# A change to a kernel

A Trainium2 kernel in raw Bass. Each change is traced through the code before it is run; then its result is given, and at the end why.

## The inputs

From the reference program:

~~~python
kernel_name = 'mk_flamingo_gated_d1_seqx_r4_db9ae3'
~~~

The reference program's inputs, by name, type and shape:

~~~text
x: float32 [16, 256, 256]
ctx_1024: float32 [16, 77, 256]
fside_Bx16xSxS2_0: float32 [16, 16, 256, 77]
fside_SxS2_0: float32 [256, 77]
mask_BxS2_bf0: bool [16, 77]
g_xattn: float32 [1]
g_ffn: float32 [1]
L0_xattn_Wq: float32 [256, 256]
L0_xattn_bq: float32 [256]
L0_xattn_Wk: float32 [256, 256]
L0_xattn_bk: float32 [256]
L0_xattn_Wv: float32 [256, 256]
L0_xattn_bv: float32 [256]
L0_xattn_Wo: float32 [256, 256]
L0_xattn_bo: float32 [256]
L0_ffn_shared_up: float32 [2, 128, 256]
L0_ffn_shared_down: float32 [2, 256, 128]
L0_ffn_routed_up: float32 [16, 128, 256]
L0_ffn_routed_down: float32 [16, 256, 128]
L0_ffn_router_w: float32 [16, 256]
~~~

## The kernel

This version passes the check below. Parts that the changes do not touch are left out, as marked.

~~~python
from contextlib import ExitStack
from itertools import product
import concourse.bass as bass
from concourse import mybir
F32 = mybir.dt.float32
U8 = mybir.dt.uint8
U32 = mybir.dt.uint32
I32 = mybir.dt.int32
ALU = mybir.AluOpType
ACT = mybir.ActivationFunctionType
X = mybir.AxisListType.X
B, T, E = 16, 256, 256
H, D, S = 16, 16, 77
N_SHARED, N_ROUTED, TOP_K, HID = 2, 16, 4, 128
# ... lines 15 to 17 left out
P = 128
TOK = 512
G = B * T // TOK
TILES = TOK // P
BPG = TOK // T
C = E // P
HPC = H // C
QN = 4
RG = P // QN
QH = H // QN
QW = QH * S
KB_W = 2 * S
ROW_GROUPS = 4
RS = 3
HEADS = [HPC * c + 2 * g + h for g in range(QN) for c in range(C) for h in range(2)]
HALF = HPC * S
HCH = -(-HALF // P)
HSP = HCH * P
# ... lines 36 to 42 stand in the diff
DUMMY = [N_ROUTED * c for c in CAP]
BLOCKS = [((b - a) * TOK * TOP_K + N_ROUTED * (P - 1)) // P for a, b in SEGS]
PAIRS = [-(-n // 2) for n in BLOCKS]
FIRST_PAIR = [sum(PAIRS[:s]) for s in range(len(SEGS))]
NPAIR = sum(PAIRS)
SEG_PAIR = [s for s in range(len(SEGS)) for _ in range(PAIRS[s])]
MAXJ = max(b - a for a, b in SEGS) * TILES
ROW = 258
YROWS = TOP_K + 1
LIST_STEP = 8
PAD_PARTS = 4
XG, YR, CR = 10, 5, 4
# ... lines 55 to 58 left out
VB = 2
V_PIECES = []
for _h in range(HPC):
    _r = _h * S
    while _r < (_h + 1) * S:
        _k = _r // P
        _n = min((_h + 1) * S, (_k + 1) * P) - _r
        V_PIECES.append((_h, _r - _h * S, _n, _k, _r % P))
        _r += _n
ROUTER_STEPS = 24
# ... lines 69 to 261 stand in the diff
    pairs = [(q,) for q in range(NPAIR)]
    if step == "DOWN" and engine != "PE":
        return [(q,) for (q,) in pairs if q % 2 == TAKES_Y[engine]]
    if step in ("RIN", "TURN", "STAGE", "UP", "DOWN", "SPREAD"):
        return pairs
    if step == "DU":
        return [(e,) for e in range(N_ROUTED)]
    if step == "DW":
        return list(product(range(N_ROUTED), range(BPG)))
# ... lines 271 to 292 left out
    for step, idx in ORDER["PE"]:
# ... lines 294 to 309 left out
def block_program(nc, x, ctxT, mask, attn_mask, g_x, g_f, wkvT, wqoT, bqk, bo, bv, wffn, wr, ident_c, tri_c, const_c,
                  ones_c, pad, out):
    with ExitStack() as es:
        def sb(name, shape, dt=F32):
            return es.enter_context(nc.sbuf_tensor(name, shape, dt))
        def sem(name):
            return es.enter_context(nc.semaphore(name))
        def sems(name, k):
            return [sem(f"{name}{i}") for i in range(k)]
# ... lines 319 to 340 left out
        xrow = sb("xrow", [P, 2, TILES, TOP_K, ROW])
# ... lines 342 to 404 left out
        bank_full, bank_free = sems("bank_full", NBANK), sems("bank_free", NBANK)
        bias_in, bv_in, am_in, ident_in, consts_in, ctx_in, kv_in, qo_in, small_in, ctx_rest_in, rt_in = (sem(s) for s in (
            "bias_in", "bv_in", "am_in", "ident_in", "consts_in", "ctx_in", "kv_in", "qo_in", "small_in", "ctx_rest_in",
            "rt_in"))
        ws_in, wr_in = sem("ws_in"), sem("wr_in")
        k_stored, ones_in = sems("k_stored", len(KW)), sem("ones_in")
        v_stored = sems("v_stored", VB)
        k_zeroed, v_zeroed, rows_zeroed, half_made = (sem(s) for s in (
            "k_zeroed", "v_zeroed", "rows_zeroed", "half_made"))
        tan_done, tbo_done = sem("tan_done"), sem("tbo_done")
        x_loaded, mask_loaded, mask_neg, mask_ready = (sem(s) for s in (
            "x_loaded", "mask_loaded", "mask_neg", "mask_ready"))
        ln_stats, ln_aggr = sems("ln_stats", 2), sems("ln_aggr", 2)
        ln_var, ln_rstd = sems("ln_var", 2), sems("ln_rstd", 2)
# ... lines 419 to 426 stand in the diff
        xg_in, y_out = sems("xg_in", XG), sems("y_out", XG)
        staged, y_act, y_dve = sem("staged"), sem("y_act"), sem("y_dve")
        x1_stored = sems("x1_stored", 2)
        c_in, c_out = sems("c_in", CR), sems("c_out", CR)
        c_part, c_sum = sem("c_part"), sem("c_sum")
        gated, out_stored = sem("gated"), sem("out_stored")
# ... lines 433 to 435 left out
        mask_v = mask.rearrange("(g b) s -> g (b s)", b=BPG)
        def bc_mid(ap, k):
            return ap.unsqueeze(1).to_broadcast([ap.shape[0], k, ap.shape[1]])
# ... lines 439 to 462 left out
        def _(sp):
# ... lines 464 to 482 left out
            def key_blocks(b):
                r = b % 2
                if b < 2:
                    sp.wait_ge(k_zeroed, 1)
                    for m in range(C):
                        wait_free(sp, ("K", (0, m)))
                else:
                    wait_full(sp, ("S", ((b - 2) // BPG, 2 * (b % BPG) + 1, QN - 1)))
# ... lines 491 to 493 left out
                for h8 in range(HPC):
                    rows = slice(D * h8, D * h8 + D)
# ... lines 496 to 500 left out
                    sp.dma_start(k_blk[rows, r, :, S * h:S * h + S], src).then_inc(kblk_loaded[r], 16)
            def value_blocks(b):
# ... lines 503 to 505 left out
                else:
                    wait_full(sp, ("PV", ((b - 2) // BPG, 2 * (b % BPG) + 1)))
                sp.wait_ge(v_stored[i % VB], 16 * (i // VB + 1))
                v_b = v_scr[i][:, j * E:(j + 1) * E].rearrange("s (c d) -> s c d", c=C)
                for h8, s0, rows, k, p0 in V_PIECES:
                    sp.dma_start(v_blk[p0:p0 + rows, r, :, k, D * h8:D * h8 + D],
                                 v_b[s0:s0 + rows, :, D * h8:D * h8 + D]).then_inc(vblk_loaded[r], 16)
            def load_experts(part):
                if part == 0:
                    sp.dma_start(w_ffn[:, 0:N_SHARED, :].rearrange("p a n -> p (a n)"), wffn[:, 0:N_SHARED * 512])\
                        .then_inc(ws_in, 16)
# ... lines 517 to 522 stand in the diff
                    wait_free(sp, ("W", (n, j)))
                sp.dma_start(x1_v[s][n - SEGS[s][0]][:, :, TOP_K, :], x_res[:, n % 2, :, :]).then_inc(x1_stored[n % 2], 16)
            def store_table(s):
# ... lines 526 to 541 left out
            def rows_in(q):
                s, r = SEG_PAIR[q], q % XG
                if q == FIRST_PAIR[s]:
                    sp.wait_ge(tab_in, 16 * (s + 1))
                    sp.wait_ge(pads_out, 16 * (len(SEGS) + N_ROUTED * (s + 1)))
                    for k in range(2):
                        sp.wait_ge(rows_out[k], 16 * TILES * TOP_K * len(range(k, SEGS[s][1], 2)))
# ... lines 549 to 599 left out
            for step, idx in ORDER["SP"]:
# ... lines 601 to 612 left out
                elif step == "MASKIN" and idx[0]:
                    load_mask(*idx)
                elif step == "KOUT":
                    store_keys(*idx)
                elif step == "VOUT":
                    store_values(*idx)
                elif step == "KB":
                    key_blocks(*idx)
                elif step == "VB":
# ... lines 622 to 627 stand in the diff
                    store_table(*idx)
                elif step == "PADS":
                    pad_lists(*idx)
                elif step == "TABLE":
                    load_table(*idx)
                elif step == "RIN":
                    rows_in(*idx)
                elif step == "FETCH":
# ... lines 636 to 644 left out
        def _(act):
# ... lines 646 to 655 left out
            def take_xt(n, c):
                u = ("XT", (n, c))
                wait_full(act, u)
                nc.scalar.activation(xq_t[:, c, :], bank(u)[:, :], ACT.Copy).then_inc(bank_free[BANK[u]], 1)
# ... lines 660 to 664 left out
            def exps(n, t, c):
                act.wait_ge(max_done, 2 * (TILES * n + t) + c + 1)
                r = (TILES * n + t) % RS
                for h in range(HPC):
                    s = scr[:, r, c, S * h:S * h + S]
                    last = nc.scalar.activation(s, s, ACT.Exp, bias=nmx[:, r, HPC * c + h:HPC * c + h + 1])
                last.then_inc(exp_done, 1)
            def take_pt(n, t, i):
                u = ("PT", (n, t, i))
                k = min(4, NCH - 4 * i)
                wait_full(act, u)
                nc.scalar.activation(p_t[:, t % 2, 4 * i:4 * i + k, :].rearrange("p k n -> p (k n)"),
                                     bank(u)[:, 0:k * P], ACT.Copy).then_inc(bank_free[BANK[u]], 1)
            def take_ot(n, j):
                u = ("OT", (n, j))
# ... lines 680 to 691 stand in the diff
                nc.scalar.activation(x2_t[:, :, T * j:T * j + T], bank(u)[:, :].rearrange("p (c n) -> p c n", c=C),
                                     ACT.Copy).then_inc(bank_free[BANK[u]], 1)
            def router_exp(n):
                act.wait_ge(r_shifted, n + 1)
                nc.scalar.activation(r_exp[:, :, :], r_exp[:, :, :], ACT.Exp).then_inc(r_exped, 1)
            def take_u(n, i):
                u = ("U", (n, i))
# ... lines 699 to 704 left out
            def take_turned(q):
                u = ("TURN", (q,))
                wait_full(act, u)
                nc.scalar.activation(x_t[:, q % 2, :], bank(u)[:, :], ACT.Copy).then_inc(bank_free[BANK[u]], 1)
# ... lines 709 to 712 left out
            def take_y(q):
# ... lines 714 to 717 left out
                for b in range(2):
                    last = nc.scalar.activation(y_sb[:, q % YR, b, :], bank(u)[:, b * E:(b + 1) * E], ACT.Copy,
                                                scale=xg[:, q % XG, b, E + 1:E + 2])
                last.then_inc(bank_free[BANK[u]], 1)
            act.wait_ge(bias_in, 16)
            for step, idx in ORDER["ACT"]:
# ... lines 724 to 727 left out
                elif step == "Q":
# ... lines 729 to 732 left out
                elif step == "EXP":
                    exps(*idx)
                elif step == "PT":
# ... lines 736 to 743 stand in the diff
                    router_exp(*idx)
                elif step == "U":
                    take_u(*idx)
                elif step == "DU":
                    gelu_all(*idx)
                elif step == "TURN":
                    take_turned(*idx)
                elif step == "UP":
# ... lines 752 to 755 left out
        def _(dve):
# ... lines 757 to 759 left out
            def take_v(i):
# ... lines 761 to 763 left out
                if i >= VB:
                    dve.wait_ge(v_stored[i % VB], 16 * (i // VB))
                wait_full(dve, u)
                nc.vector.tensor_tensor(v_st[0:S, i % VB, :].rearrange("p (j n) -> p j n", j=2),
                                        bank(u)[0:S, :].rearrange("p (j n) -> p j n", j=2),
                                        bc_mid(bv_b[0:S, :], 2), ALU.add).then_inc(bank_free[BANK[u]], 1)
# ... lines 770 to 838 left out
            def residual(n, j):
                u = ("O", (n, j))
                rows = x_res[:, n % 2, 2 * j:2 * j + 2, :]
# ... lines 842 to 866 left out
            def pick_experts(n):
# ... lines 868 to 905 left out
                rows = xrow[:, n % 2, :, :, :].rearrange("p t k w -> p (t k) w")
# ... lines 907 to 993 left out
            def shared_out(n, j):
                u = ("W", (n, j))
                rows = x_res[:, n % 2, 2 * j:2 * j + 2, :]
# ... lines 997 to 1000 left out
            def gated_out(e, j):
# ... lines 1002 to 1006 left out
                for t in (2 * j, 2 * j + 1):
                    rows = x_res[:, (G - 1) % 2, t, :]
                    last = nc.vector.scalar_tensor_tensor(out=rows, in0=bank(u)[:, (t % 2) * E:(t % 2 + 1) * E],
# ... lines 1010 to 1012 left out
            def stage(q):
# ... lines 1014 to 1021 left out
                for b in range(2):
                    e = experts[2 * ((q - FIRST_PAIR[s]) % LIST_STEP) + b]
                    last = nc.vector.tensor_copy(w_up[:, q % 2, b, :],
                                                 w_ffn[:, bass.ds(e, 1), 0:2 * P].rearrange("p a n -> p (a n)"))
                last.then_inc(staged, 1)
            def take_y(q):
# ... lines 1028 to 1031 left out
                for b in range(2):
                    last = nc.vector.tensor_scalar(y_sb[:, q % YR, b, :], bank(u)[:, b * E:(b + 1) * E],
# ... lines 1034 to 1046 left out
            for step, idx in ORDER["DVE"]:
# ... lines 1048 to 1085 left out
                elif step == "SUM":
                    add_up(*idx)
        @block.gpsimd
        def _(pool):
            bound = nc.gpsimd.alloc_register("bound")
            def root(k, done, t0, t1):
                pool.wait_ge(ln_var[k], done)
                nc.gpsimd.tensor_tensor(rstd[:, k, t0:t1], ve[:, k, t0:t1], neg_half[:, t0:t1], ALU.pow)\
                    .then_inc(ln_rstd[k], 1)
# ... lines 1095 to 1101 stand in the diff
                        xrow[:, n % 2, t, k, :], None).then_inc(rows_out[n % 2], 16)
            def spread(q):
                s, u = SEG_PAIR[q], ("DOWN", (q,))
# ... lines 1105 to 1113 left out
            nc.gpsimd.memset(xrow[:, :, :, :, E:ROW], 0.0).then_inc(rows_zeroed, 1)
# ... lines 1115 to 1126 left out
        def _(pe):
# ... lines 1128 to 1173 left out
            def scores(n, t, i):
# ... lines 1175 to 1183 left out
                for c in range(C):
                    for g in groups:
                        u, rows = ("S", (n, t, g)), slice(RG * g, RG * g + RG)
# ... lines 1187 to 1372 left out
def kernel(x, ctx_1024, fside_Bx16xSxS2_0, fside_SxS2_0, mask_BxS2_bf0, g_xattn, g_ffn, L0_xattn_Wq, L0_xattn_bq,
# ... lines 1374 to 1389 left out
    rows = [np.arange(N_ROUTED)] + [np.arange(N_ROUTED) * cap for cap in CAP] + [np.arange(MAXJ) * P]
# ... lines 1391 to 1421 left out
~~~

## The check

Each version is built for the chip and then run in the instruction-level simulator with its race detector on. The run must end, and the outputs must be finite and agree with the reference within bounds. A version can fail by a data race, a semaphore race, a deadlock, NaN or inf, wrong values, a read of memory that it has not written, or a refusal by the build. The simulator fills memory that was never written with NaN and refuses most reads of bytes that still belong to an earlier tile.

## Change 1, to the kernel above

~~~diff
--- before.py
+++ after.py
@@ -36,7 +36,7 @@
 NCH = C * HCH
 VW = P + HPC
 CTX = B * S
-SEGS = ((0, 5), (5, 7))
+SEGS = ((0, 4), (4, 7))
 ROUTED = SEGS[-1][1]
 SEG_OF = [s for s, (a, b) in enumerate(SEGS) for _ in range(a, b)]
 CAP = [(b - a) * TOK + P for a, b in SEGS]
@@ -69,193 +69,193 @@
 TABLE_STEPS = 18
 DUE = {
     "PE": {
-        "K": (859, 999, 2180, 2394, 3655, 5281,),
-        "V": (1139, 1414, 1933, 2534, 3416, 3891, 5774, 5947,),
-        "XT": (1312, 1356, 3328, 3372, 6164, 6208, 12049, 12093, 16148, 16192, 20024, 20068, 23900, 23944, 30456,
-            31597,),
-        "Q": (1587, 1760, 4534, 4751, 8956, 9129, 12962, 13179, 17091, 17482, 20967, 21358, 24843, 25234, 32490,
-            33125,),
-        "S": (2106, 2125, 2143, 2162, 2320, 2339, 2357, 2376, 2707, 2726, 2744, 2763, 5207, 5226, 5244, 5263, 5700,
-            5719, 5737, 5756, 6418, 6437, 6455, 6474, 7067, 7086, 7104, 7123, 7776, 7795, 7813, 7832, 10082, 10101,
-            10119, 10138, 10434, 10453, 10471, 10490, 10764, 10783, 10801, 10820, 11354, 11373, 11391, 11410, 14172,
-            14191, 14209, 14228, 14716, 14735, 14753, 14772, 15021, 15040, 15058, 15077, 15547, 15566, 15584, 15603,
-            18048, 18067, 18085, 18104, 18592, 18611, 18629, 18648, 18897, 18916, 18934, 18953, 19423, 19442, 19460,
-            19479, 21924, 21943, 21961, 21980, 22468, 22487, 22505, 22524, 22773, 22792, 22810, 22829, 23299, 23318,
-            23336, 23355, 26041, 26060, 26078, 26097, 26350, 26369, 26387, 26406, 26604, 26623, 26641, 26660, 27196,
-            27215, 27233, 27252, 34479, 34498, 34516, 34535, 37173, 37192, 37210, 37229, 39278, 39297, 39315, 39334,
-            39568, 39587, 39605, 39624,),
-        "PT": (3084, 3128, 3172, 3272, 3589, 3633, 5097, 5141, 5185, 6120, 6256, 6300, 6727, 6897, 6941, 7591, 7635,
-            7679, 7701, 8129, 8173, 9972, 10016, 10060, 11011, 11055, 11099, 11242, 11663, 11707, 11888, 13698,
-            13915, 13937, 14025, 14069, 14790, 14946, 14990, 15503, 15621, 15665, 16350, 17655, 17916, 17938, 17982,
-            18026, 18666, 18822, 18866, 19379, 19497, 19541, 20226, 21531, 21792, 21814, 21858, 21902, 22542, 22698,
-            22742, 23255, 23373, 23417, 24102, 25407, 25668, 25690, 25734, 25778, 26851, 26895, 26939, 27084, 27505,
-            27549, 27703, 28721, 28765, 28787, 29062, 34457, 35420, 36649, 36693, 39524, 39914, 40973, 42276, 42507,
-            42897, 43704, 44526, 44570,),
-        "PV": (4064, 4299, 5421, 6492, 7356, 7850, 9737, 10199, 11428, 12510, 14246, 14481, 15268, 15792, 18122,
-            18357, 19144, 19668, 21998, 22233, 23020, 23544, 25806, 26115, 27270, 28269, 33760, 35185, 38409, 41678,
-            43381, 44752,),
-        "OT": (4707, 6853, 8211, 10593, 13135, 14898, 16236, 18774, 20112, 22650, 23988, 26487, 30412, 35556, 42096,
-            45174,),
-        "O": (4924, 7183, 8439, 10838, 13352, 15095, 16574, 18971, 20450, 22847, 24326, 26678, 30962, 35780, 42551,
-            45357,),
-        "X2": (5656, 8085, 9347, 11932, 13981, 16027, 17699, 19903, 21575, 23779, 25451, 27592, 32446, 36422, 43337,
-            46077,),
-        "R": (8259, 12158, 16394, 20270, 24146, 27917, 36721, 46943,),
-        "RK": (9302, 12917, 17264, 21140, 25016, 28676, 37593,),
-        "U": (8612, 8784, 12338, 12745, 16747, 16919, 20623, 20795, 24499, 24671, 28097, 28504, 38644, 39352, 47395,
-            48219,),
-        "W": (9391, 9564, 13525, 13742, 17309, 17743, 21185, 21619, 25061, 25495, 29417, 31641, 40995, 42724, 48853,
-            49658,),
-        "DU": (50293, 52196, 53841, 54014, 54535, 54708, 55229, 55402, 55923, 56096, 56617, 56790, 57311, 57484,
-            58005, 58178,),
-        "DW": (50928, 51477, 52736, 53380, 54187, 54274, 54361, 54448, 54881, 54968, 55055, 55142, 55575, 55662,
-            55749, 55836, 56269, 56356, 56443, 56530, 56963, 57050, 57137, 57224, 57657, 57744, 57831, 57918, 58351,
-            58438, 58525, 58612,),
-        "TURN": (28892, 29015, 29290, 29334, 30324, 30368, 30874, 30918, 31509, 31553, 32358, 32402, 33037, 33081,
-            33672, 33716, 34369, 34413, 35097, 35141, 35692, 35736, 36561, 36605, 37085, 37129, 37638, 38039, 38365,
-            39190, 39234, 39826, 39870, 40389, 40885, 40929, 41260, 41913, 41957, 42232, 42919, 43616, 43660, 44482,
-            44592, 45218, 45622, 45666, 45897, 46033, 46855, 46899, 47307, 47351, 48131, 48175, 48765, 48809, 49570,
-            49614, 50205, 50249, 50840, 50884, 51389, 51433, 52108, 52152, 52648, 52692, 53292, 53336,),
-        "UP": (29106, 29198, 29950, 30042, 30500, 30592, 31135, 31227, 31814, 31906, 32663, 32755, 33298, 33390,
-            33995, 34087, 34553, 34645, 35464, 35600, 36143, 36235, 36901, 36993, 37501, 37947, 38083, 38816, 38908,
-            39642, 39734, 40205, 40297, 40793, 41168, 41494, 41586, 42140, 42415, 43153, 43245, 44108, 44200, 44660,
-            45082, 45530, 45805, 45941, 46311, 46403, 47123, 47215, 47757, 47849, 48391, 48483, 49026, 49118, 49831,
-            49923, 50466, 50558, 51015, 51107, 51564, 51656, 52369, 52461, 52918, 53010, 53467, 53559,),
-        "DOWN": (29590, 29855, 30134, 30229, 30684, 30779, 31319, 31414, 31998, 32263, 32847, 32942, 33482, 33577,
-            34179, 34274, 34737, 35002, 35953, 36048, 36327, 36466, 37311, 37406, 37682, 38175, 38270, 39000, 39095,
-            40015, 40110, 40433, 40528, 41304, 41399, 42001, 42320, 42963, 43058, 43748, 43843, 44292, 44387, 44987,
-            45262, 45710, 46121, 46216, 46495, 46760, 47567, 47662, 47941, 48036, 48575, 48670, 49210, 49475, 50015,
-            50110, 50650, 50745, 51199, 51294, 51748, 52013, 52553, 52823, 53102, 53197, 53651, 53746,),
+        "K": (859, 999, 1933, 2147, 2534, 3734,),
+        "V": (1139, 1414, 2361, 3383, 3874, 5264, 5790, 6007,),
+        "XT": (1312, 1356, 3295, 3339, 6246, 6290, 11601, 11645, 16290, 16334, 20118, 20162, 26617, 26661, 31257,
+            31577,),
+        "Q": (1587, 1760, 4517, 4734, 7355, 7572, 12086, 12483, 16661, 16878, 20806, 21152, 26980, 27153, 33197,
+            33682,),
+        "S": (2073, 2092, 2110, 2129, 2287, 2306, 2324, 2343, 2674, 2693, 2711, 2730, 5190, 5209, 5227, 5246, 5716,
+            5735, 5753, 5772, 7046, 7065, 7083, 7102, 7969, 7988, 8006, 8025, 8771, 8790, 8808, 8827, 9235, 9254,
+            9272, 9291, 9922, 9941, 9959, 9978, 10479, 10498, 10516, 10535, 11733, 11752, 11770, 11789, 14019, 14038,
+            14056, 14075, 14328, 14347, 14365, 14384, 14701, 14720, 14738, 14757, 15291, 15310, 15328, 15347, 18201,
+            18220, 18238, 18257, 18510, 18529, 18547, 18566, 18887, 18906, 18924, 18943, 19477, 19496, 19514, 19533,
+            21563, 21582, 21600, 21619, 22284, 22303, 22321, 22340, 22668, 22687, 22705, 22724, 23407, 23426, 23444,
+            23463, 28744, 28763, 28781, 28800, 29321, 29340, 29358, 29377, 32528, 32547, 32565, 32584, 34463, 34482,
+            34500, 34519, 36057, 36076, 36094, 36113, 36685, 36704, 36722, 36741, 37306, 37325, 37343, 37362, 39460,
+            39479, 39497, 39516,),
+        "PT": (3051, 3095, 3139, 3239, 3556, 3600, 5080, 5124, 5168, 5963, 6180, 6224, 6586, 6767, 6811, 7925, 8215,
+            8259, 9338, 9596, 9640, 9860, 10231, 10275, 10423, 10832, 10876, 11036, 11362, 11579, 11689, 12829,
+            12873, 13563, 13607, 13997, 14948, 14992, 15036, 15179, 15600, 15644, 15825, 16378, 16422, 17631, 17675,
+            17763, 19134, 19178, 19222, 19365, 19830, 20096, 20629, 20673, 21325, 21519, 22218, 22262, 22624, 22821,
+            22865, 23319, 23481, 23525, 23732, 24253, 24297, 26016, 28505, 28722, 29484, 30049, 30093, 31213, 32102,
+            32506, 33638, 33855, 33899, 35220, 35529, 35709, 37262, 37413, 37457, 38640, 38729, 38773, 40022, 40613,
+            40701, 40767, 42269, 42313,),
+        "PV": (4047, 4282, 5437, 6351, 7120, 8536, 9996, 10553, 11127, 11807, 13112, 14093, 15365, 16055, 17224,
+            18275, 19551, 20394, 21637, 22389, 23084, 24018, 24491, 28862, 30890, 32690, 34629, 36131, 38177, 39225,
+            41436, 42474,),
+        "OT": (4690, 6707, 9018, 11080, 12439, 14454, 16834, 18640, 20762, 22777, 24815, 29277, 33109, 36553, 39798,
+            42896,),
+        "O": (4907, 6873, 9388, 11406, 12656, 14775, 17051, 18961, 20979, 22911, 25583, 29528, 33370, 36824, 40066,
+            43079,),
+        "X2": (5672, 7528, 10788, 12042, 13519, 15685, 17719, 19786, 23363, 23680, 26573, 30292, 34324, 37571, 42038,
+            43928,),
+        "R": (7745, 12259, 15875, 19916, 23838, 30523, 37902, 44468,),
+        "RK": (8491, 13067, 16616, 20717, 24770, 31488, 38684,),
+        "U": (8043, 8281, 12895, 13347, 16444, 17459, 20222, 21347, 24319, 25844, 31621, 34152, 39053, 39534, 44923,
+            45652,),
+        "W": (8845, 9062, 13651, 13824, 17855, 18028, 21872, 22045, 27788, 28549, 35047, 35264, 40811, 43663, 46286,
+            47091,),
+        "DU": (47726, 50319, 52225, 53588, 54217, 54390, 54911, 55084, 55605, 55778, 56299, 56472, 56993, 57166,
+            57687, 57860,),
+        "DW": (49054, 49957, 50818, 51136, 52765, 53270, 53948, 54130, 54563, 54650, 54737, 54824, 55257, 55344,
+            55431, 55518, 55951, 56038, 56125, 56212, 56645, 56732, 56819, 56906, 57339, 57426, 57513, 57600, 58033,
+            58120, 58207, 58294,),
+        "TURN": (24726, 24859, 24995, 25756, 25800, 26339, 26797, 26841, 27700, 27744, 28818, 29189, 29233, 29888,
+            31125, 31169, 31533, 32602, 32646, 33153, 33921, 34959, 35003, 35573, 35731, 36597, 36641, 37707, 37751,
+            38596, 38795, 39934, 39978, 40657, 40723, 41763, 41902, 42430, 42940, 43344, 43388, 43619, 43972, 44835,
+            44879, 45564, 45608, 46198, 46242, 47003, 47047, 47638, 47682, 48178, 48409, 48453, 48966, 49010, 49590,
+            49634, 50044, 50275, 50774, 51092, 51410, 51454, 52137, 52181, 52677, 52721, 53226, 53544,),
+        "UP": (24903, 25039, 25491, 26155, 26247, 26705, 27326, 27418, 27961, 28053, 29097, 29796, 30431, 30798,
+            31396, 31918, 32010, 32925, 33017, 34060, 34537, 35437, 35617, 35965, 36461, 37479, 37615, 38412, 38504,
+            39706, 39842, 40429, 40521, 41344, 41671, 41946, 42177, 42804, 43252, 43527, 43836, 44376, 44743, 45190,
+            45282, 45824, 45916, 46459, 46551, 47264, 47356, 47899, 47991, 48317, 48592, 48684, 49141, 49233, 49773,
+            49865, 50183, 50682, 51000, 51318, 51593, 51685, 52398, 52490, 52947, 53039, 53452, 53856,),
+        "DOWN": (25131, 25396, 26060, 26383, 26478, 26885, 27510, 27605, 28145, 28410, 29701, 30336, 30703, 31301,
+            31823, 32146, 32241, 33543, 33965, 34368, 34864, 35775, 35870, 36366, 36997, 37807, 38082, 38863, 38958,
+            40239, 40334, 40984, 41079, 41807, 42082, 42335, 42709, 42984, 43432, 44016, 44111, 44648, 45095, 45374,
+            45469, 46008, 46103, 46643, 46738, 47448, 47543, 48083, 48222, 48497, 48776, 48871, 49325, 49678, 50088,
+            50492, 50587, 50905, 51223, 51498, 51777, 52042, 52582, 52852, 53131, 53357, 53761, 54035,),
     },
     "ACT": {
-        "K": (1027, 1167, 4226, 4286, 4845, 5449,),
-        "XT": (1384, 1434, 3918, 4176, 6304, 8251, 12185, 12443, 16404, 16662, 20280, 20538, 24156, 24414, 30560,
-            31695,),
-        "Q": (1788, 1961, 4735, 4952, 9182, 9472, 13331, 13391, 17580, 17895, 21456, 21771, 25332, 25647, 32710,
-            33326,),
-        "EXP": (2456, 2792, 3000, 3355, 3619, 3968, 5832, 6040, 6445, 6653, 6917, 7266, 7474, 7829, 8498, 8726,
-            10432, 10818, 11026, 11381, 11672, 12235, 12757, 13451, 14522, 14730, 15138, 15346, 16096, 16454, 16788,
-            17244, 18398, 18606, 19014, 19222, 19808, 20330, 20664, 21120, 22274, 22482, 22890, 23098, 23684, 24206,
-            24540, 24996, 26402, 26660, 26868, 27223, 27487, 28000, 28284, 28680, 34945, 35480, 39096, 39631, 40555,
-            41390, 42133, 43073,),
-        "PT": (3208, 3264, 3320, 3563, 3827, 3883, 5169, 5225, 5281, 6248, 6354, 6410, 6861, 7175, 7231, 7682, 7738,
-            7794, 8351, 8407, 8463, 10044, 10100, 10156, 11234, 11290, 11346, 11589, 11880, 12150, 12493, 13787,
-            14164, 14199, 14255, 14311, 14938, 15044, 15100, 15575, 15693, 15749, 16732, 17955, 18011, 18046, 18102,
-            18158, 18814, 18920, 18976, 19451, 19569, 19625, 20608, 21831, 21887, 21922, 21978, 22034, 22690, 22796,
-            22852, 23327, 23445, 23501, 24484, 25707, 25763, 25798, 25854, 25910, 27076, 27132, 27188, 27431, 27909,
-            27965, 28228, 29073, 29186, 29603, 29659, 34555, 36060, 36827, 36883, 40161, 40217, 41090, 42661, 42717,
-            42981, 43866, 44652, 44708,),
-        "OT": (4795, 7125, 8301, 10768, 13281, 14994, 16354, 18870, 20230, 22746, 24106, 26610, 30510, 35688, 42469,
-            45246,),
-        "COPY": (5618, 8037, 9258, 11936, 13950, 15932, 17681, 20016, 21557, 23892, 25433, 27695, 32382, 36414,),
-        "X2": (5782, 8201, 9422, 12100, 14114, 16304, 17845, 20180, 21721, 24056, 25597, 27859, 32660, 36663, 43409,
-            46162,),
-        "REXP": (8706, 12549, 16712, 20588, 24464, 28208, 36987, 47209,),
-        "U": (8934, 9122, 12569, 13093, 16996, 17184, 20872, 21060, 24748, 24936, 28492, 29221, 38844, 40398, 47679,
-            48419,),
-        "DU": (50494, 52397, 54042, 54215, 54736, 54909, 55430, 55603, 56124, 56297, 56818, 56991, 57512, 57685,
-            58206, 58379,),
-        "TURN": (29016, 29129, 29489, 29546, 30396, 30453, 30946, 31003, 31581, 31638, 32546, 32603, 33109, 33166,
-            33744, 33801, 34441, 34498, 35366, 35423, 35946, 36003, 36713, 36770, 37343, 37400, 37710, 38111, 38478,
-            39517, 39574, 40047, 40104, 40498, 40976, 41033, 41333, 42019, 42076, 42604, 43016, 43752, 43809, 44595,
-            44743, 45296, 45694, 45751, 45969, 46105, 46927, 46984, 47565, 47622, 48203, 48260, 48837, 48894, 49642,
-            49699, 50277, 50334, 50912, 50969, 51461, 51518, 52180, 52237, 52761, 52818, 53364, 53421,),
-        "UP": (29409, 29449, 30070, 30162, 30620, 30712, 31255, 31347, 31934, 32026, 32783, 32875, 33418, 33510,
-            34115, 34207, 34673, 34765, 35738, 35906, 36263, 36355, 37135, 37303, 37621, 38067, 38203, 38936, 39028,
-            39839, 40007, 40358, 40458, 41125, 41293, 41811, 41979, 42773, 42941, 43544, 43712, 44228, 44320, 44800,
-            45202, 45650, 45925, 46061, 46431, 46523, 47357, 47525, 47877, 47969, 48511, 48603, 49146, 49238, 49951,
-            50043, 50586, 50678, 51135, 51227, 51684, 51776, 52489, 52581, 53038, 53130, 53587, 53679,),
-        "DOWN": (29883, 30257, 30807, 31442, 32291, 32970, 33605, 34302, 35281, 36116, 36578, 37457, 37975, 38393,
-            39432, 40273, 40891, 41726, 42519, 43459, 44136, 44510, 45385, 46244, 46788, 47739, 48064, 48698, 49503,
-            50138, 50773, 51322, 52041, 52676, 53225, 53774,),
+        "K": (1027, 1167, 4193, 4253, 4828, 4888,),
+        "XT": (1384, 1434, 3885, 4143, 6956, 7006, 11732, 11990, 16484, 16534, 20359, 20617, 26736, 26786, 32110,
+            32256,),
+        "Q": (1788, 1961, 4718, 4948, 7556, 8173, 12452, 12790, 16863, 17309, 21017, 21473, 27181, 27354, 33993,
+            34234,),
+        "EXP": (2423, 2759, 2967, 3322, 3586, 3935, 5679, 5937, 6343, 6551, 7681, 7889, 8994, 9380, 9644, 9943,
+            10207, 10506, 10770, 11119, 11433, 11782, 12244, 12582, 14369, 14755, 14963, 15318, 15609, 16014, 16276,
+            16973, 18555, 18941, 19149, 19504, 20096, 20409, 21137, 21756, 22381, 22589, 22994, 23202, 23516, 23865,
+            24129, 25533, 29094, 29705, 30645, 31311, 32878, 33432, 34826, 35304, 36430, 36984, 37981, 38479, 39241,
+            39577, 40333, 41167,),
+        "PT": (3175, 3231, 3287, 3530, 3794, 3850, 5152, 5208, 5264, 6145, 6252, 6308, 6759, 6865, 6921, 8117, 8431,
+            8487, 9588, 9852, 9908, 10151, 10415, 10471, 10714, 11028, 11084, 11377, 11641, 11697, 12040, 12901,
+            12957, 13657, 13713, 14047, 15171, 15227, 15283, 15526, 15867, 15923, 15958, 16584, 16640, 17897, 17953,
+            18009, 19357, 19413, 19469, 19712, 19908, 20324, 20905, 20961, 21533, 22092, 22290, 22346, 22797, 22903,
+            22959, 23410, 23724, 23830, 24073, 24357, 24413, 26336, 28577, 28772, 30351, 30457, 30610, 31929, 32200,
+            32619, 34053, 34294, 34350, 35777, 35833, 35946, 37519, 37575, 37889, 38952, 39008, 39064, 40217, 40962,
+            41075, 41756, 42341, 42397,),
+        "OT": (4778, 6815, 9330, 11327, 12512, 14705, 16923, 18891, 20855, 22853, 24887, 29430, 33214, 36766, 39973,
+            42968,),
+        "X2": (5887, 7616, 10978, 12114, 13607, 15817, 17847, 19858, 23466, 23780, 26686, 30407, 34442, 37799, 42110,
+            44000,),
+        "REXP": (8097, 12562, 16222, 20304, 24337, 30981, 38317, 44734,),
+        "U": (8243, 8522, 13095, 13547, 16675, 17659, 20667, 21568, 24519, 26151, 32306, 34492, 39785, 40273, 45164,
+            45852,),
+        "DU": (47927, 50520, 52426, 53789, 54418, 54591, 55112, 55285, 55806, 55979, 56500, 56673, 57194, 57367,
+            57888, 58061,),
+        "TURN": (24798, 24937, 25067, 26037, 26094, 26432, 26876, 26933, 27772, 27829, 28890, 29648, 30294, 30513,
+            31254, 31815, 31872, 32674, 32731, 33936, 34385, 35247, 35512, 35889, 35981, 37405, 37462, 37924, 38422,
+            38895, 39184, 40103, 40160, 41018, 41110, 41852, 41974, 42502, 43018, 43416, 43473, 43691, 44050, 45050,
+            45107, 45677, 45734, 46311, 46368, 47116, 47173, 47751, 47808, 48250, 48481, 48538, 49038, 49095, 49703,
+            49760, 50116, 50347, 50846, 51164, 51482, 51539, 52209, 52266, 52790, 52847, 53339, 53616,),
+        "UP": (25023, 25159, 25869, 26296, 26392, 26836, 27446, 27538, 28081, 28173, 29480, 30126, 30570, 31086,
+            31647, 32070, 32160, 33264, 33768, 34194, 34657, 35569, 35737, 36123, 36816, 37631, 37849, 38687, 38855,
+            40023, 40063, 40754, 40922, 41588, 41812, 42066, 42297, 42924, 43372, 43647, 43956, 44496, 44882, 45310,
+            45402, 45944, 46036, 46579, 46671, 47384, 47476, 48019, 48111, 48437, 48712, 48804, 49261, 49353, 49893,
+            49985, 50303, 50802, 51120, 51438, 51713, 51805, 52518, 52610, 53067, 53159, 53572, 53976,),
+        "DOWN": (25424, 26211, 26601, 27633, 28438, 30041, 31001, 31985, 32534, 34109, 35162, 36038, 37320, 38337,
+            39099, 40669, 41503, 42205, 42832, 43555, 44404, 45224, 45592, 46226, 47031, 47666, 48345, 48899, 49618,
+            50211, 50710, 51346, 52070, 52705, 53254, 53884,),
     },
     "DVE": {
-        "V": (1340, 1615, 3491, 3560, 4647, 4831, 6921, 6990,),
-        "LN1": (530, 2840, 5012, 11352, 15653, 19529, 23405, 29112,),
-        "LN1B": (831, 3158, 5988, 11901, 16000, 19876, 23752, 29696,),
-        "MASK": (1118, 5888, 8279, 12357, 16667, 20543, 24419, 27992,),
-        "ROWS": (1418, 3629, 10585, 14675, 18551, 22427, 27862, 32473,),
-        "S": (2208, 2249, 2290, 2331, 2524, 2565, 2606, 2647, 3035, 3076, 3117, 3298, 5411, 5452, 5493, 5610, 6128,
-            6169, 6210, 6251, 6520, 6561, 6602, 6643, 7169, 7210, 7251, 7292, 7878, 7919, 7960, 8001, 10184, 10225,
-            10266, 10307, 10715, 10756, 10797, 10838, 11031, 11150, 11311, 11547, 12041, 12082, 12123, 12164, 14274,
-            14315, 14356, 14397, 14890, 14931, 14972, 15013, 15206, 15247, 15288, 15407, 16301, 16342, 16383, 16424,
-            18150, 18191, 18232, 18273, 18766, 18807, 18848, 18889, 19082, 19123, 19164, 19283, 20177, 20218, 20259,
-            20300, 22026, 22067, 22108, 22149, 22642, 22683, 22724, 22765, 22958, 22999, 23040, 23159, 24053, 24094,
-            24135, 24176, 26154, 26195, 26236, 26277, 26555, 26596, 26637, 26678, 26871, 26990, 27151, 27192, 27385,
-            27426, 27467, 27669, 34581, 34622, 34663, 34762, 38647, 38746, 38787, 38828, 39380, 39421, 39462, 39503,
-            39696, 39737, 39836, 40105,),
-        "MAX": (2372, 2448, 2688, 2764, 3339, 3415, 5651, 5812, 6292, 6368, 6684, 6845, 7333, 7487, 8042, 8203,
-            10348, 10424, 10879, 10955, 11588, 11664, 12205, 12281, 14438, 14599, 15054, 15130, 15924, 16225, 16465,
-            16541, 18314, 18475, 18930, 19006, 19724, 20101, 20341, 20417, 22190, 22351, 22806, 22882, 23600, 23977,
-            24217, 24293, 26318, 26479, 26719, 26795, 27233, 27309, 27710, 27786, 34861, 34937, 39012, 39233, 39544,
-            39620, 40233, 40309,),
-        "PV": (4327, 4562, 5727, 6760, 7683, 8118, 10000, 10500, 11740, 12907, 14514, 14805, 15568, 16140, 18390,
-            18681, 19444, 20016, 22266, 22557, 23320, 23892, 26069, 26394, 27584, 29365, 34023, 35448, 38869, 41941,
-            43644, 45015,),
-        "O": (5207, 7409, 8640, 11072, 13553, 15329, 17097, 19205, 20973, 23081, 24849, 26912, 31163, 35981, 42763,
-            45558,),
-        "LN2": (5291, 7563, 8724, 11191, 13637, 15448, 17181, 19324, 21057, 23200, 24933, 27031, 31247, 36065, 42847,
-            45642,),
-        "LN2B": (5534, 7789, 9174, 11825, 13866, 15848, 17597, 19800, 21473, 23676, 25349, 27508, 32298, 36330,
-            43236, 45920,),
-        "R": (8467, 12457, 16617, 20493, 24369, 28125, 36929, 47151,),
-        "GATE": (8844, 12577, 16767, 20643, 24519, 28236, 37249, 47393,),
-        "IDX": (9375, 12992, 17337, 21213, 25089, 28794, 37724,),
-        "W": (9635, 9765, 13757, 13943, 17673, 17944, 21549, 21820, 25885, 25963, 29618, 31842, 41196, 42967, 49054,
-            49859,),
-        "DW": (51043, 51769, 52851, 53495, 54302, 54390, 54478, 54566, 54996, 55084, 55172, 55260, 55690, 55778,
-            55866, 55954, 56507, 56595, 56683, 56771, 57174, 57262, 57350, 57438, 57836, 57924, 58012, 58100, 58498,
-            58586, 58674, 58762,),
-        "TABLE": (25425, 38042,),
-        "STAGE": (28566, 29054, 29307, 29450, 30070, 30162, 30620, 30712, 31367, 31682, 31934, 32026, 32783, 32875,
-            33418, 33510, 34115, 34349, 34704, 34803, 35584, 35720, 36272, 36406, 37021, 37666, 37984, 38589, 38688,
-            38954, 39088, 39778, 39877, 40385, 40449, 40913, 41288, 41614, 41706, 42260, 42535, 43312, 43376, 44228,
-            44320, 44780, 45202, 45762, 45996, 46230, 46431, 46523, 47243, 47335, 47965, 48265, 48633, 48948, 49146,
-            49238, 50092, 50156, 50663, 50727, 51135, 51369, 51711, 51857, 52530, 52594, 53038, 53130,),
-        "DOWN": (29978, 30352, 30902, 31595, 32386, 33065, 33700, 34407, 35125, 36185, 36589, 37579, 38502, 39146,
-            40146, 40556, 41427, 42124, 43086, 43871, 44415, 45110, 45833, 46339, 46883, 47878, 48178, 48861, 49617,
-            50233, 50868, 51427, 52136, 52946, 53320, 53894,),
-        "SUM": (47723, 48023, 48323, 48478, 49462, 49937, 50320, 50508, 51556, 51965, 52375, 52694, 53739, 54056,
-            54654, 54809, 55348, 55512, 56042, 56197, 56352, 56859, 57019, 57526, 57681, 58188, 58343, 58850,),
+        "V": (1340, 1615, 3458, 3657, 4776, 6388, 7749, 7818,),
+        "LN1": (530, 2807, 4956, 10755, 15248, 19434, 25196, 30013,),
+        "LN1B": (831, 3125, 5932, 11117, 15762, 19746, 26394, 30546,),
+        "MASK": (1118, 5832, 9534, 12312, 17019, 21863, 25670, 35037,),
+        "ROWS": (1418, 3527, 10148, 14522, 18708, 23672, 29247, 36052,),
+        "S": (2175, 2216, 2257, 2298, 2491, 2532, 2573, 2614, 3002, 3043, 3084, 3265, 5355, 5396, 5437, 5554, 6072,
+            6113, 6154, 6195, 7152, 7313, 7354, 7395, 8071, 8112, 8483, 8524, 9062, 9103, 9144, 9185, 9712, 9873,
+            9914, 9955, 10363, 10404, 10445, 10562, 11035, 11076, 11257, 11298, 11835, 11876, 11993, 12034, 14121,
+            14162, 14203, 14244, 14652, 14693, 14734, 14775, 14968, 15087, 15443, 15484, 15978, 16019, 16060, 16151,
+            18307, 18348, 18389, 18430, 18838, 18879, 18920, 18961, 19154, 19273, 19705, 19971, 20214, 20255, 20296,
+            20752, 22048, 22089, 22130, 22171, 22520, 22561, 22602, 22643, 22921, 22962, 23003, 23044, 23802, 23843,
+            23884, 23925, 28846, 28887, 28928, 28969, 29435, 29476, 29517, 29558, 32630, 32671, 32712, 32753, 34578,
+            34619, 34660, 34701, 36182, 36223, 36264, 36305, 36792, 36833, 36874, 36915, 37408, 37525, 37566, 37665,
+            39768, 39809, 39908, 39949,),
+        "MAX": (2339, 2415, 2655, 2731, 3306, 3382, 5595, 5671, 6236, 6312, 7597, 7673, 8910, 8986, 9226, 9302, 9996,
+            10072, 10603, 10679, 11339, 11500, 12160, 12236, 14285, 14446, 14816, 14892, 15525, 15902, 16192, 16683,
+            18471, 18632, 19002, 19078, 20012, 20088, 21053, 21667, 22212, 22288, 22769, 22845, 23085, 23520, 23966,
+            25449, 29010, 29086, 29599, 29675, 32794, 32870, 34742, 34818, 36346, 36594, 36956, 37110, 37706, 37840,
+            40218, 40637,),
+        "PV": (4310, 4545, 5747, 6614, 7512, 8825, 10278, 10950, 11415, 12075, 13476, 14361, 15677, 16598, 17487,
+            18547, 19886, 20667, 21963, 22684, 23435, 24708, 24793, 29162, 31339, 32953, 34894, 36422, 38675, 39625,
+            41699, 42737,),
+        "O": (5151, 7074, 9634, 11607, 12920, 15009, 17252, 19195, 21589, 23161, 25784, 29751, 33571, 37032, 40294,
+            43280,),
+        "LN2": (5235, 7193, 9753, 11691, 13004, 15128, 17336, 19314, 21743, 23315, 25868, 29835, 33655, 37186, 40459,
+            43364,),
+        "LN2B": (5478, 7436, 10486, 11917, 13400, 15601, 17633, 19629, 23239, 23596, 26260, 30208, 33888, 37449,
+            41920, 43788,),
+        "R": (7953, 12467, 16101, 20164, 24270, 30744, 38110, 44676,),
+        "GATE": (8153, 12590, 16268, 20337, 24378, 31009, 38345, 44921,),
+        "IDX": (8565, 13140, 16759, 20793, 24878, 31744, 38760,),
+        "W": (9378, 9456, 13852, 14025, 18056, 18229, 22364, 22442, 27989, 28750, 35248, 35465, 41012, 43864, 46488,
+            47292,),
+        "DW": (49169, 50101, 50933, 51348, 52880, 53385, 54063, 54245, 54678, 54766, 54854, 54942, 55480, 55568,
+            55656, 55744, 56142, 56230, 56318, 56406, 56804, 56892, 56980, 57068, 57466, 57554, 57642, 57730, 58148,
+            58236, 58324, 58412,),
+        "TABLE": (21129, 39107,),
+        "STAGE": (24042, 24320, 25138, 25391, 25612, 26336, 26621, 26825, 27446, 27680, 28081, 28173, 29377, 29955,
+            30686, 30918, 31516, 32038, 32130, 33045, 33137, 34180, 34979, 35557, 35737, 36670, 36734, 37607, 37782,
+            39567, 39710, 39850, 39990, 40579, 40713, 41464, 41791, 42083, 42297, 42924, 43484, 43718, 43956, 44496,
+            44863, 45406, 45470, 45947, 46260, 46579, 46671, 47384, 47718, 48019, 48319, 48437, 48712, 48946, 49412,
+            49476, 50043, 50189, 50303, 50802, 51120, 51438, 51713, 51805, 52518, 52610, 53067, 53159,),
+        "DOWN": (25525, 26534, 27008, 27738, 28533, 30459, 31424, 32269, 33775, 34491, 35965, 36507, 37930, 39020,
+            40372, 41107, 41996, 42458, 43107, 44139, 44771, 45528, 46173, 46766, 47631, 48232, 48620, 49004, 49801,
+            50615, 51028, 51621, 52165, 52975, 53480, 54158,),
+        "SUM": (45251, 45615, 45792, 46018, 47066, 47476, 47795, 48077, 49257, 49534, 49888, 50391, 51990, 52252,
+            52668, 53219, 55099, 55325, 55832, 55987, 56494, 56649, 57156, 57311, 57818, 57973, 58500, 58655,),
     },
     "POOL": {
-        "RT1": (733, 3043, 5215, 11765, 15856, 19732, 23608, 29570,),
-        "RT2": (5419, 7691, 8852, 11675, 13768, 15576, 17309, 19637, 21185, 23513, 25061, 27389, 32200, 36193, 43138,
-            45770,),
-        "SCAT": (9643, 10151, 10659, 11167, 13260, 13858, 14366, 14874, 17605, 18113, 18621, 19129, 21481, 21989,
-            22497, 23005, 25357, 25865, 26373, 26881, 29062, 29660, 32290, 34322, 38058, 39328, 40344, 41360,),
-        "SPREAD": (30168, 30422, 30676, 30930, 31184, 31438, 31692, 31946, 32798, 33052, 33306, 33560, 33814, 34068,
-            34830, 35084, 35338, 35592, 36283, 36537, 36791, 37045, 37550, 37804, 38566, 38820, 39074, 39836, 40090,
-            40852, 41106, 41868, 42122, 42376, 42630, 42884, 43228, 43482, 43736, 43990, 44244, 44510, 44764, 45205,
-            45478, 45928, 46337, 46591, 46881, 47135, 47832, 48086, 48340, 48594, 48848, 49102, 49596, 49850, 50231,
-            50485, 50866, 51120, 51415, 51669, 52134, 52388, 52769, 53041, 53318, 53572, 53867, 54121,),
+        "RT1": (733, 3010, 5159, 10958, 15530, 19637, 26252, 30388,),
+        "RT2": (5363, 7321, 10357, 11819, 13132, 15440, 17535, 19442, 23093, 23443, 26162, 29963, 33790, 37314,
+            41822, 43690,),
+        "SCAT": (8833, 9341, 9849, 10447, 13408, 13916, 14424, 14932, 17027, 17625, 18133, 18641, 21061, 21569,
+            22077, 22585, 25146, 26596, 27358, 28374, 32012, 33028, 34134, 34896, 39028, 39536, 40298, 41060,),
+        "SPREAD": (25654, 25908, 26342, 27104, 27866, 28120, 28882, 29136, 29390, 29644, 30134, 30554, 31094, 31519,
+            32520, 32774, 33536, 33880, 34642, 35404, 35658, 36060, 36314, 36602, 37413, 38025, 38430, 40044, 40806,
+            41568, 41912, 42166, 42420, 42674, 42928, 43182, 43436, 43780, 44034, 44288, 44542, 44866, 45317, 45623,
+            45877, 46268, 46522, 46861, 47124, 47726, 47980, 48327, 48581, 48835, 49089, 49343, 49711, 49965, 50304,
+            50710, 50964, 51218, 51472, 51726, 52163, 52417, 52798, 53070, 53347, 53601, 53977, 54253,),
     },
     "SP": {
-        "XIN": (151, 2360, 4500, 10966, 15248, 19124, 23000, 28077,),
+        "XIN": (151, 2360, 4458, 10360, 14860, 19042, 24462, 29629,),
         "L_1": (2780,),
         "L_S": (4542,),
         "W_IN": (3200, 4878,),
-        "KOUT": (1772, 4416, 5802,),
-        "VOUT": (2318, 2402, 4374, 4458, 5760, 5844, 7360, 7402,),
-        "KB": (1268, 1814, 2444, 5424, 6520, 7878, 11008, 11456, 15290, 15649, 19166, 19525, 23042, 23401, 28119,
-            30303,),
-        "VB": (3366, 3870, 4920, 6856, 8214, 10462, 12773, 14744, 16055, 18620, 19931, 22496, 23807, 27489, 29799,
-            35622,),
-        "X1": (9851, 14029, 18030, 21906, 27447, 31961, 43153,),
-        "MASKIN": (0, 1226, 5996, 8718, 12465, 16775, 20651, 24527,),
-        "OUT": (58770, 58858,),
-        "TABLE1": (25893, 38510,),
-        "TABLE": (27993, 40266,),
-        "PADS": (25935, 26313, 26691, 27069, 38552, 38930, 39308, 39686,),
-        "RIN": (28455, 28724, 28825, 28926, 29026, 29127, 29228, 29329, 29430, 29698, 30639, 30844, 31098, 31352,
-            31606, 31860, 32114, 32383, 33220, 33474, 33728, 33982, 34236, 34490, 35252, 35521, 36126, 36227, 36705,
-            36959, 37213, 37467, 37972, 38241, 40064, 40165, 40350, 40451, 40551, 41274, 41528, 42290, 42544, 42798,
-            43052, 43306, 43650, 43904, 44158, 44427, 44666, 44932, 45186, 45627, 45900, 46350, 46759, 47028, 47303,
-            47643, 48598, 48741, 48884, 49026, 49553, 50056, 50713, 50855, 51056, 51198, 51761, 52170,),
-        "FETCH": (47129, 47171, 47213, 47255, 48842, 48984, 49127, 49169, 50813, 50963, 51156, 51299, 52918, 53056,
-            53376, 53511, 54859, 54958, 55058, 55556, 55827, 56098, 56595, 56640, 56756, 57514, 57559, 58207,),
-        "STORE": (47886, 48186, 48486, 48699, 49822, 50156, 50483, 50671, 51719, 52128, 52538, 52857, 53902, 54219,
-            54817, 55000, 55511, 55675, 56205, 56360, 56515, 57022, 57182, 57689, 57844, 58351, 58506, 59013,),
+        "KOUT": (1772, 4374, 5844,),
+        "VOUT": (2318, 2402, 4416, 4500, 5886, 6465, 7826, 7895,),
+        "KB": (1268, 1814, 2444, 5424, 7148, 9303, 10024, 11835, 14902, 15393, 19084, 19579, 24705, 26318, 30142,
+            34565,),
+        "VB": (3366, 3870, 4920, 6614, 8799, 10816, 12255, 14356, 16318, 18538, 20657, 23235, 25713, 29125, 33211,
+            36394,),
+        "COPY": (5760, 7520, 10570, 12171, 13484, 15729, 17717, 19915, 23823, 23907, 26654, 30478, 34059, 37533,),
+        "X1": (9639, 14111, 18315, 23193, 28836, 35551, 43959,),
+        "MASKIN": (0, 1226, 5940, 9681, 12759, 17127, 23151, 26940,),
+        "OUT": (58420, 58508,),
+        "TABLE1": (21597, 39575,),
+        "TABLE": (23739, 41331,),
+        "PADS": (21639, 22017, 22395, 22773, 39617, 39995, 40373, 40751,),
+        "RIN": (23991, 24260, 24361, 24504, 24604, 25041, 25142, 25243, 25344, 25612, 26217, 26738, 26839, 27536,
+            28288, 28542, 29671, 29940, 30041, 30562, 30662, 31037, 31516, 31941, 32942, 33715, 33958, 34302, 35064,
+            35826, 36080, 36898, 36999, 37268, 37835, 38447, 38852, 41129, 41230, 41990, 42334, 42603, 42842, 43096,
+            43350, 43604, 43858, 44202, 44456, 44725, 44994, 45340, 46223, 46431, 46573, 46840, 47271, 48205, 48305,
+            48569, 48712, 48981, 49662, 50093, 50481, 50750, 50851, 50952, 51179, 51349, 51719, 52399,),
+        "FETCH": (44826, 44868, 44910, 44952, 46338, 46531, 46674, 46716, 48448, 48490, 48670, 49082, 51095, 51137,
+            51279, 51819, 54675, 54717, 54759, 54801, 55820, 55865, 56513, 56559, 57207, 57252, 57900, 57945,),
+        "STORE": (45441, 45778, 45955, 46181, 47229, 47639, 47958, 48406, 49420, 49763, 50051, 51053, 52153, 52500,
+            52831, 53382, 55262, 55488, 55995, 56150, 56657, 56812, 57319, 57474, 57987, 58136, 58663, 58818,),
     },
 }
 def indices(engine, step):
@@ -419,8 +419,9 @@
         xn_ready, row_ready, xr_ready = sem("xn_ready"), sem("row_ready"), sem("xr_ready")
         kblk_loaded, vblk_loaded = sems("kblk_loaded", 2), sems("vblk_loaded", 2)
         max_done, exp_done, rden_done = sem("max_done"), sem("exp_done"), sem("rden_done")
-        router, r_shifted, r_exped, selected, slots_ready, copied = (sem(s) for s in (
-            "router", "r_shifted", "r_exped", "selected", "slots_ready", "copied"))
+        router, r_shifted, r_exped, selected, slots_ready = (sem(s) for s in (
+            "router", "r_shifted", "r_exped", "selected", "slots_ready"))
+        copied = sems("copied", 2 * BPG)
         rows_out = sems("rows_out", 2)
         tabled, pads_known, tab_ready, tab_out, tab_in, pads_out = (sem(s) for s in (
             "tabled", "pads_known", "tab_ready", "tab_out", "tab_in", "pads_out"))
@@ -517,6 +518,11 @@
                 else:
                     sp.dma_start(w_ffn[:, N_SHARED:, :].rearrange("p a n -> p (a n)"), wffn[:, N_SHARED * 512:])\
                         .then_inc(wr_in, 16)
+            def copy_rows(n, j):
+                sp.wait_ge(row_ready, TILES * n + 2 * j + 2)
+                for t in (2 * j, 2 * j + 1):
+                    rows = xrow[:, n % 2, t, :, 0:E]
+                    sp.dma_start(rows[:, 1:, :], rows[:, 0:1, :].to_broadcast([P, TOP_K - 1, E])).then_inc(copied[BPG * (n % 2) + j], 16)
             def store_x1(n):
                 s = SEG_OF[n]
                 for j in range(BPG):
@@ -622,6 +628,8 @@
                     value_blocks(*idx)
                 elif step == "W_IN":
                     load_experts(*idx)
+                elif step == "COPY":
+                    copy_rows(*idx)
                 elif step == "X1":
                     store_x1(*idx)
                 elif step == "TABLE1":
@@ -680,12 +688,6 @@
                 wait_full(act, u)
                 nc.scalar.activation(o_t[:, :, T * j:T * j + T], bank(u)[:, :].rearrange("p (c n) -> p c n", c=C),
                                      ACT.Copy).then_inc(bank_free[BANK[u]], 1)
-            def copy_rows(n, j):
-                act.wait_ge(row_ready, TILES * n + 2 * j + 2)
-                for t in (2 * j, 2 * j + 1):
-                    last = nc.scalar.activation(xrow[:, n % 2, t, 1:TOP_K, 0:E],
-                                                bc_mid(xrow[:, n % 2, t, 0, 0:E], TOP_K - 1), ACT.Copy)
-                last.then_inc(copied, 1)
             def take_x2(n, j):
                 u = ("X2", (n, j))
                 wait_full(act, u)
@@ -736,8 +738,6 @@
                     take_pt(*idx)
                 elif step == "OT":
                     take_ot(*idx)
-                elif step == "COPY":
-                    copy_rows(*idx)
                 elif step == "X2":
                     take_x2(*idx)
                 elif step == "REXP":
@@ -1095,7 +1095,7 @@
             def scatter(n, t):
                 s = SEG_OF[n]
                 pool.wait_ge(slots_ready, n + 1)
-                pool.wait_ge(copied, BPG * n + t // 2 + 1)
+                pool.wait_ge(copied[BPG * (n % 2) + t // 2], 32 * (n // 2 + 1))
                 for k in range(TOP_K):
                     nc.gpsimd.indirect_dma_start(
                         xs[s][:, :], bass.IndirectOffsetOnAxis(ap=slot[:, n % 2, t, k:k + 1], axis=0),
~~~

### Trace

1. Hunks in order.
 - `SEGS` goes from `((0, 5), (5, 7))` to `((0, 4), (4, 7))`. It feeds `CAP`, `DUMMY`, `BLOCKS`, `PAIRS`, `FIRST_PAIR`, `MAXJ` and the `rows_out` counts.
 - `DUE` gets new times under every engine. `COPY` leaves "ACT" and appears under "SP".
 - `copied` changes from one semaphore to `sems("copied", 2 * BPG)`, four of them.
 - `copy_rows` is added on SP as two DMAs in `xrow`, with an SP branch for it. The ACT function and its branch go.
 - `scatter` on Pool waits on `copied[BPG * (n % 2) + t // 2]` for `32 * (n // 2 + 1)`.

2. Segment arithmetic. TOK=512, TILES=4, BPG=2, G=8.
 - Before: BLOCKS = (10240+2032)//128 = 95 and (4096+2032)//128 = 47, so PAIRS = 48, 24.
 - After: (8192+2032)//128 = 79 and (6144+2032)//128 = 63, so PAIRS = 40, 32. NPAIR stays 72 and FIRST_PAIR = [0, 40].
 - The list index `(q - FIRST_PAIR[s]) % LIST_STEP` counts from the segment's first pair; whole groups of 8 leave no short last list if lists are loaded by eights. 40 and 32 are both multiples of 8.
 - MAXJ falls from 20 to 16. The largest tile number in a segment is 3*4+3 = 15, which fits `np.arange(MAXJ) * P`.
 - CAP = 2176 and 1664, each TOK times its groups plus P, so one expert taking every token still fits. The slices of the constant table are in left-out lines.

3. Do the `rows_out` counts in `rows_in` still name finished scatters? For s=0, `len(range(k, 4, 2))` is 2 for both k, so 16*4*4*2 = 512 on each semaphore: groups 0,2 and 1,3. For s=1, range to 7 gives 4 and 3: groups 0,2,4,6 and 1,3,5. Could group 4 help meet the 512? Its scatter follows the reuse of slot 0, whose guard on group 2 lies in left-out DVE lines that the diff does not alter. `x1_v[s][n - SEGS[s][0]]` gives 0..3 and 0..2, consistent with the split.

4. The copy's operands. `rows = xrow[:, n % 2, t, :, 0:E]` is [128, 4, 256] with row step 258. The destination `rows[:, 1:, :]` is [128, 3, 256]; the source `rows[:, 0:1, :]` broadcasts to [128, 3, 256] with step 0. Both are SBUF and F32, so there is no cast, which the Trainium skill would tie to the GpSimd queue. Partitions come from dim 0 and the last dim is contiguous. The skill's DMA page forbids a destination naming an element twice but lets a source repeat. The destination rows start at 258, 516 and 774 and are 256 long, so none overlap. Source is row 0 and destinations are rows 1..3, disjoint. Descriptors are 3 per partition and 8 partitions per engine, far below 65,535.

5. Does the source hold its data? `sp.wait_ge(row_ready, TILES * n + 2 * j + 2)` is the same value that ACT waited for: (0,0) 2, (0,1) 4, (3,0) 14, (6,1) 28. Both tiles 2j and 2j+1 are covered, as two increments per half follow from the count. The wait stands before both DMAs on SP.

6. The completion count. Each (n, j) starts two DMAs, each adding 16, on `copied[BPG * (n % 2) + j]`.
 - n=0: index 0 and 1, wait 32*1 = 32.
 - n=1: index 2 and 3, wait 32.
 - n=3: index 2 and 3, second use, wait 64.
 - n=6: index 0 and 1, fourth use (0,2,4,6), wait 128 = 32*4. Copies exist for n=0..6.
 The two DMAs may finish in either order, yet the wait asks for the sum of both. Could increments of n+2 stand in for one of n? Copy n+2 needs `row_ready` of n+2, written after slot n%2 is given back through `rows_out`, which needs scatter n, which waited here. The separate j semaphores matter too: with one semaphore, j=1 could fill j=0's count. The split prevents that.

7. WAR on the new read and writes. Copy n rewrites rows 1..3 of slot n%2 while scatter n-2 might still be reading. The row 0 write has the same hazard, and copy follows it by `row_ready`. The exact DVE wait is left out, but the old ACT writes had the same order. The new asynchronous read of row 0 must end before DVE rewrites it for n+2. That chain is copy DMA, `copied`, Pool scatter, `rows_out[n % 2]`, DVE. DMA completion is in it, not mere issue.

8. Pool's `memset(xrow[:, :, :, :, E:ROW])` and the expert columns lie in 256..257, outside 0:E. The copy touches neither, so no order with them is needed. Scatter reads those columns after `slots_ready`.

9. Removed ACT block: its one wait (`row_ready`) and one increment (`copied`) go together. The printed waits on `copied` number one, in `scatter`, and it is changed. A second wait would have to hide in left-out lines. ACT has no bank release in the removed block, so no `bank_free` count shifts.

10. Can SP, in order, block on a copy that itself needs a later SP step? `COPY` has 14 times, matching 7*2.
 - (0,0): SP 5760, DVE LN2B 5478. DVE before it needs V(4) at 4776, hence VOUT(2) at 4416, and LN1(2) at 4956, hence XIN(2) at 4458. VB(0) is 3366. All are earlier on SP.
 - (0,1): 7520 against 7436. V(6) at 7749 comes after, so VOUT(6) at 7826 can follow the copy.
 - (2,1): 15729 against 15601; LN1(4) at 15248 needs XIN at 14860.
 - (4,0),(4,1): 23823 and 23907 against 23239 and 23596, before STAGE(0) at 24042 and RIN(0) at 23991.
 - (5,1): 30478 against 30208; LN1(7) at 30013 needs XIN at 29629.
 - (6,1): 37533 against 37449.
 No cycle appears.

11. Other SP waits under the new order. KB(3) 5424 follows S(0,3,3) 5246; KB(7) 11835 follows 11789; KB(15) 34565 follows 34519. VB(4) 8799 follows PV(1,1) 8536; VB(15) 36394 follows 36131. These agree.

12. Segment boundaries in the order. DVE TABLE(0) 21129 follows IDX(3) 20793; TABLE(1) 39107 follows IDX(6) 38760. RIN(0) 23991 follows SCAT(3,3) 22585 and SP TABLE 23739. RIN(40), the 41st, is 42334, after SP TABLE 41331 and SCAT(6,3) 41060. FETCH has 28 entries; the 17th (group 4) is 54675, after the last SPREAD 54253. The boundary sits at 16 tiles, matching 4*TILES.

13. Resources: three more semaphores against the 256 on the core, of which some are reserved; the full total cannot be formed. No printed SBUF allocation grows: MAXJ shrinks and `xrow` is unchanged. Bank assignment `BANK` is computed in left-out lines.

14. Weighing: no fault found in the printed lines. The riskiest access is the asynchronous DMA read of row 0 and write of rows 1..3, closed by `pool.wait_ge(copied[BPG * (n % 2) + t // 2], 32 * (n // 2 + 1))` with one semaphore per slot half. The remaining risk is in unseen table and bank code, a deadlock or a race there. The forecast is a pass.

Verdict before the run: it passes the check (chance of passing: 84 in 100).

### Result

The version passed the check. It also gave the right result on a Trainium2 chip.

## Why change 1 passed

A near version failed with a semaphore race:

~~~text
SemaphoreRace: SP (I-316) increments semaphore 168:copied0 from 64 to 80 and is not ordered after Pool (I-7030)'s wait for it >= 64, which can be met by SP (I-270) (incremented it to 48), SP (I-271) (incremented it to 64) and also by SP (I-271) (incremented it to 64) and this update: on hardware the wait may pass after either.
~~~

From that version to this one:

~~~diff
--- before.py
+++ after.py
@@ -422,5 +422,5 @@
         router, r_shifted, r_exped, selected, slots_ready = (sem(s) for s in (
             "router", "r_shifted", "r_exped", "selected", "slots_ready"))
-        copied = sems("copied", BPG)
+        copied = sems("copied", 2 * BPG)
         rows_out = sems("rows_out", 2)
         tabled, pads_known, tab_ready, tab_out, tab_in, pads_out = (sem(s) for s in (
@@ -523,5 +523,5 @@
                 for t in (2 * j, 2 * j + 1):
                     rows = xrow[:, n % 2, t, :, 0:E]
-                    sp.dma_start(rows[:, 1:, :], rows[:, 0:1, :].to_broadcast([P, TOP_K - 1, E])).then_inc(copied[j], 16)
+                    sp.dma_start(rows[:, 1:, :], rows[:, 0:1, :].to_broadcast([P, TOP_K - 1, E])).then_inc(copied[BPG * (n % 2) + j], 16)
             def store_x1(n):
                 s = SEG_OF[n]
@@ -1096,5 +1096,5 @@
                 s = SEG_OF[n]
                 pool.wait_ge(slots_ready, n + 1)
-                pool.wait_ge(copied[t // 2], 32 * (n + 1))
+                pool.wait_ge(copied[BPG * (n % 2) + t // 2], 32 * (n // 2 + 1))
                 for k in range(TOP_K):
                     nc.gpsimd.indirect_dma_start(
~~~

The copies moved from ACT, where one in-order queue raised `copied`, to SP DMAs. The DMA page says completion is not FIFO per issuing engine, and that two DMAs in flight on one semaphore can fill each other's count.

The near version had `copied[j]` and `32 * (n + 1)`. The message's wait for 64 on `copied0` fits group 1. SP (I-270) and SP (I-271) raise it to 48 and 64. Each group adds 32 to `copied0`, so SP (I-316), which raises it from 64 to 80, is a copy of group 2. Group 2 uses slot 0, whose reuse depends on the scatters of group 0, not group 1. Nothing orders that increment after Pool's wait for group 1 or after the increments that this wait counts, so the wait may pass with part of copy 1 missing.

`copied[BPG * (n % 2) + j]` leaves only groups of one parity on one semaphore, so the next group on it after n is n+2. Copy n+2 waits for `row_ready` of the same `xrow` slot. Writing that slot again should need `rows_out[n % 2]`, raised by the scatters of n, which follow `pool.wait_ge(copied[BPG * (n % 2) + t // 2], 32 * (n // 2 + 1))`. The DVE line waiting on `rows_out` is left out; the clean race check supports it. Both DMAs of a half are summed: 32 for n = 0, 128 for n = 6.

The trace in hindsight. The forecast was right. Step 6 decided it: increments of n+2 cannot stand in for n, because slot reuse runs through `rows_out` after Pool's wait. It named the j split but did not try neighbouring groups n and n+1 on one semaphore, which is the near version's fault. Steps 3, 6 and 7 rested on the left-out DVE guard, step 8 on the left-out writers of columns 256 and 257, and step 13 on the unseen `BANK`. The pass settles the doubts about deadlock and races for this check; the chip run gave the right result.

To carry over. When a copy moves from an in-order engine to DMAs, check for each wait whether the next increment on that semaphore is ordered after it or after the increments that it counts; with a two-slot buffer, reuse orders group n+2 but not group n+1, so, unless something else orders group n+1, each slot needs its own semaphore.
